# Causal attention with normalisation, then routed-expert state updates and refinement

A Trainium2 kernel in raw Bass, and a series of changes to it. Each change is traced through the code, then its result is given.

`attention` handles eight sequences of 512 tokens and 16 heads: TensorE forms scores by query for the row maxima and by key for the probabilities, using a ring of four PSUM banks for its main fills, and the normalised rows go to DRAM. `experts` then runs the stages of `FIRST`, `ROUND` and `LAST`, which give each sequence two control iterations (`it` 1 and 2) and one refinement (`it` 3), with the sequences taken in pairs. There TensorE fills a ring of two PSUM banks and three control slots of two banks each, ScalarE evaluates the activations, and VectorE and GpSimd do the elementwise work. Explicit semaphores order the engines: a `filled` count rises once per fill, and a `freed` count, starting at one, rises once per fill that has been read out.

## The inputs

The reference program's inputs, by name, type and shape:

~~~text
L0_attn_encodings: float32 [8, 512, 256]
L0_attn_attn_W: float32 [256, 768]
L0_attn_attn_b: float32 [768]
L0_attn_out_W: float32 [256, 256]
L0_attn_out_b: float32 [256]
L0_ffn_integration_weight: float32 [256]
L0_ffn_mu: float32 [256]
L0_ffn_router_w1: float32 [256, 64]
L0_ffn_router_b1: float32 [64]
L0_ffn_router_w2: float32 [64, 8]
L0_ffn_router_b2: float32 [8]
L0_ffn_halt_w1: float32 [256, 64]
L0_ffn_halt_b1: float32 [64]
L0_ffn_halt_w2: float32 [64, 1]
L0_ffn_halt_b2: float32 [1]
L0_ffn_expert_w1: float32 [8, 512, 64]
L0_ffn_expert_b1: float32 [8, 64]
L0_ffn_expert_w2: float32 [8, 64, 768]
L0_ffn_expert_b2: float32 [8, 768]
L0_ffn_shared_w1: float32 [512, 64]
L0_ffn_shared_b1: float32 [64]
L0_ffn_shared_w2: float32 [64, 768]
L0_ffn_shared_b2: float32 [768]
L0_ffn_shared_weight: float32 []
L0_ffn_refine_w1: float32 [256, 512]
L0_ffn_refine_b1: float32 [512]
L0_ffn_refine_w2: float32 [512, 256]
L0_ffn_refine_b2: float32 [256]
~~~

## The kernel

This version passes the check below. Parts that the changes do not touch are left out, as marked.

~~~python
from contextlib import ExitStack
import concourse.bass as bass
from concourse import mybir
ALU = mybir.AluOpType
ACT = mybir.ActivationFunctionType
AX = mybir.AxisListType
F32 = mybir.dt.float32
BF16 = mybir.dt.bfloat16
F16 = mybir.dt.float16
U32 = mybir.dt.uint32
P = 128
SEQS = 8
TOK = 512
NT = TOK // P
D = 256
KC = D // P
HEADS = 16
HS = D // HEADS
HPC = P // HS
STACK = 6 * HS
QK_SCALE = 1.0 / 4.0
VW = 32
NEG = -1.0e30
EPS = 1e-5
Q_PARTS = (0, 0, 0, 1, 1, 2)
K_PARTS = (0, 1, 2, 0, 1, 0)
E = 8
HID = 64
EC = E * HID // P
FC = EC + 1
HCOLS = FC * P
CTRL = 3 * D
RH = 2 * D
RC = RH // P
DT = 0.1
STREAMS = 3
# ... lines 37 to 39 left out
    def next(self):
        self.n += 1
        return self.before + self.n
    def end(self):
        assert self.n == self.per_round, (self.n, self.per_round)
NORM_STEPS = 6
# ... lines 46 to 72 left out
def rsqrt_guess(act, nc, n, sems, rnd):
# ... lines 74 to 77 left out
    nc.scalar.activation(n["rstd"][:], n["log"][:], ACT.Exp, scale=-0.5).then_inc(rstd_raw, 1)
def normalised(nc, out, res, n):
    for t in range(NT):
        last = nc.vector.tensor_scalar(out[:, t, :], res[:, t, :], n["mv"][:, t, 0:1], n["rstd"][:, t:t + 1],
                                       ALU.subtract, ALU.mult)
    return last
def attention(nc, encodings, attn_W, attn_b, out_W, out_b, parts_dram, normed_dram):
    with ExitStack() as ctx:
        def sb(name, shape, dt):
            return ctx.enter_context(nc.sbuf_tensor(name, shape, dt))
        primed = []
        def sem(name, start=0):
            s = ctx.enter_context(nc.semaphore(name))
            if start:
                primed.append((s, start))
            return s
        ps = ctx.enter_context(nc.psum_tensor("att_ps", [P, 8, 512], F32))
        MAIN, MAXIMA, OUTPUTS, TURNED = 4, 4, 6, 7
        wqk = sb("wqk", [P, KC, 2, D], F32)
        wv = sb("wv", [P, KC, D], F32)
        wo = sb("wo", [P, KC, D], F32)
        bias_row = sb("bias_row", [1, 2, D], F32)
        bias_qk = sb("bias_qk", [P, 4], F32)
        bias_v = sb("bias_v", [P, D], F32)
        bias_o = sb("bias_o", [P, D], F32)
        one = sb("one", [1, 2], F32)
        ident = sb("ident", [P, P], F32)
        identb = sb("identb", [P, P], BF16)
        mask_q = sb("mask_q", [P, P], BF16)
        mask_k = sb("mask_k", [P, P], BF16)
        x_in = [sb(f"x_in{p}", [P, NT, D], F32) for p in range(2)]
        xo = [sb(f"xo{p}", [P, NT, D], F32) for p in range(2)]
        xT = sb("xT", [P, KC, TOK], F32)
        qk32 = sb("qk32", [P, 4, TOK], F32)
        parts = sb("parts", [P, 3, 4, TOK], BF16)
        q_stack = [sb(f"q_stack{p}", [STACK + 2, HEADS, TOK], BF16) for p in range(2)]
# ... lines 114 to 139 left out
        stack_full = [[sem(f"stack_full{p}{m}") for m in range(2)] for p in range(2)]
        outputs_filled = sem("outputs_filled")
        turned_filled = sem("turned_filled")
        max_step = sem("max_step")
        max_ready = sem("max_ready", 1)
        max_rows_full = [sem(f"max_rows_full{p}") for p in range(2)]
        heads_ready = sem("heads_ready", 1)
        attn_step = sem("attn_step")
        attn_ready = sem("attn_ready", 1)
        res_ready = sem("res_ready")
        norm_step = sem("norm_step")
        norm_sems = (sem("var_ready"), sem("rstd_step"), sem("rstd_raw"))
        normed_ready = sem("normed_ready")
        normed_stored = sem("normed_stored", 1)
        PAIRS = HEADS // 2
        BLOCKS = 5
        MAX_USES = PAIRS * BLOCKS // 2
        MAX_AT = ((0, 1), (2,), (3,), (4,), (5,), (6,), (7,), ())
        WEIGHT_LOADS = KC * 3 + 5
        FRONT = ["x0", "x1", "q0", "q1", "k0", "k1", "v0", "v1"]
        TAIL = ["a0", "a1", "o0", "o1"]
        def fills(tail, front):
            names = []
            for j in range(PAIRS):
# ... lines 164 to 169 left out
        class Step:
            def __init__(self, b, half, p, uses, names):
                self.b, self.half, self.p, self.uses, self.names = b, half, p, uses, names
                self.tail, self.front = "a0" in names and "e00" in names, "x0" in names
            def spot(self, name):
                n = self.names.index(name)
                return n % MAIN, self.uses + n // MAIN
        FIRST = 2 * len(FRONT) // MAIN
        SECOND = FIRST + len(fills(False, True)) // MAIN
        FULL = len(fills(True, True)) // MAIN
# ... lines 180 to 182 left out
        def sequences(eng, front, maxima, step, tail):
            for b in range(2):
                front(Step(b - 2, -1, b, b * len(FRONT) // MAIN, FRONT))
            maxima(0, 0, 0)
            step(Step(0, 0, 0, FIRST, fills(False, True)), True)
            with eng.Fori(0, 2) as i:
                step(Step(2 * i + 1, i, 1, 2 * FULL * i + SECOND, fills(True, True)), True)
                step(Step(2 * i + 2, i + 1, 0, 2 * FULL * i + SECOND + FULL, fills(True, True)), True)
            step(Step(5, 2, 1, SECOND + 4 * FULL, fills(True, True)), True)
            step(Step(6, 3, 0, STEP_6, fills(True, False)), True)
            step(Step(7, 3, 1, STEP_7, fills(True, False)), False)
            tail(Step(8, 4, 0, STEP_8, TAIL))
# ... lines 195 to 198 left out
        def _(sp):
# ... lines 200 to 243 left out
            def tail(st):
                sp.wait_ge(normed_ready, st.b)
                sp.dma_start(normed_out[st.b - 1], normed[:]).then_inc(normed_stored, 16)
            def step(st, more):
                b, p = st.b, st.p
                if isinstance(b, int) and b == 0:
                    load_x(2, 0)
                if st.tail:
                    tail(st)
                if st.front and not (isinstance(b, int) and b == 5):
                    load_x(b + 3, 1 - p)
                if st.front:
                    store_parts(b + 2)
                    load_stacks(b + 2, p, 0)
                if more:
                    maxima(b + 1, 1 - p, 0)
                if st.front:
                    bank, use = st.spot("e74")
                    sp.wait_ge(main_filled[bank], use + 1)
                    load_stacks(b + 2, p, 1)
            sequences(sp, front, maxima, step, tail)
            sp.wait_ge(normed_stored, 16 * SEQS + 1)
        @block.gpsimd
        def _(pool):
            steps = Steps(0, 0)
            g = nc.gpsimd
            g.memset(ident[:], 1.0).then_inc(const_step, 1)
            pool.wait_ge(const_step, steps.next())
            g.affine_select(out=ident[:], in_=ident[:], compare_op=ALU.is_equal, fill=0.0,
                            base=0, pattern=[[-1, P]], channel_multiplier=1).then_inc(const_step, 1)
            pool.wait_ge(const_step, steps.next())
            g.tensor_copy(identb[:], ident[:]).then_inc(const_step, 1)
            pool.wait_ge(const_step, steps.next())
            for mask, step in ((mask_q, 1), (mask_k, -1)):
                g.memset(mask[:], 0.0).then_inc(const_step, 1)
                pool.wait_ge(const_step, steps.next())
                g.affine_select(out=mask[:], in_=mask[:], compare_op=ALU.is_ge, fill=NEG,
                                base=0, pattern=[[-step, P]], channel_multiplier=step).then_inc(const_step, 1)
                pool.wait_ge(const_step, steps.next())
            g.memset(neg_max[:, HEADS:, :], 0.0).then_inc(const_step, 1)
            pool.wait_ge(const_step, steps.next())
            g.memset(one[:], 1.0).then_inc(consts, 1)
            pool.wait_ge(consts, 1)
            for p in range(2):
                g.memset(values[p][:], 0.0).then_inc(const_step, 1)
                pool.wait_ge(const_step, steps.next())
                g.memset(values[p][:, :, :, HS:HS + 1], 1.0).then_inc(const_step, 1)
                pool.wait_ge(const_step, steps.next())
            g.memset(k_stack[0][STACK:STACK + 2, :, :], 1.0).then_inc(const_step, 1)
            pool.wait_ge(const_step, steps.next())
            g.memset(k_stack[1][STACK:STACK + 2, :, :], 1.0).then_inc(consts, 1)
            pool.wait_ge(consts, 2)
            pool.wait_ge(weights_in, 16 * WEIGHT_LOADS)
            def residual(b, p, nth):
                pool.wait_ge(x_full[p], 16 * (nth + 1))
                if not (isinstance(b, int) and b < 2):
                    pool.wait_ge(res_ready, b - 1)
                g.tensor_tensor(xo[p][:], x_in[p][:], bias_o[:].unsqueeze(1).to_broadcast([P, NT, D]),
                                ALU.add).then_inc(x_added, 1)
            residual(0, 0, 0)
            residual(1, 1, 0)
            with pool.Fori(1, SEQS // 2) as i:
                residual(2 * i, 0, i)
                residual(2 * i + 1, 1, i)
        @block.scalar
        def _(act):
            nc.scalar.preload_act_table_set("natural_log_exp_and_others")
            act.wait_ge(bias_ps, 1)
            nc.scalar.mul(bias_qk[:, 0:2], ps[:, OUTPUTS, 0:2], QK_SCALE)
            nc.scalar.copy(bias_qk[:, 2:4], ps[:, OUTPUTS, 2:4]).then_inc(bias_ok, 1)
            act.wait_ge(bias_ok, 1)
            def filled(st, name):
                bank, use = st.spot(name)
                act.wait_ge(main_filled[bank], use + 1)
                return ps[:, bank, :], main_freed[bank]
            def turn_x(st):
                src, free = filled(st, "x0")
                nc.scalar.copy(xT[:, 0, :], src).then_inc(free, 1)
            def project(st, kind):
                s = st.b + 2
                if kind == "q":
                    act.wait_ge(parts_ready, 2 * s + 1)
                    act.wait_ge(parts_stored, 96 * s + 1)
                scale = QK_SCALE if kind == "q" else 1.0
                for c in range(KC):
                    m = c + (0 if kind == "q" else KC)
                    src, free = filled(st, f"{kind}{c}")
                    nc.scalar.activation(qk32[:, m, :], src, ACT.Identity, bias=bias_qk[:, m:m + 1], scale=scale)
                    nc.scalar.activation(parts[:, 0, m, :], src, ACT.Identity, bias=bias_qk[:, m:m + 1],
                                         scale=scale).then_inc(free, 1)
            def front(st):
                turn_x(st)
                project(st, "q")
                project(st, "k")
            def maxima(s, p, nth):
                pass
            def heads(b, g):
# ... lines 341 to 374 left out
            def filled(st, name):
                bank, use = st.spot(name)
                dve.wait_ge(main_filled[bank], use + 1)
                return ps[:, bank, :], main_freed[bank]
# ... lines 379 to 412 left out
            def pair_maxima(s, pair):
                for u in range(BLOCKS):
                    k = BLOCKS * pair + u
                    dve.wait_ge(max_filled[k % 2], MAX_USES * s + k // 2 + 1)
                    bank, h = ps[:, MAXIMA + k % 2, :], 2 * pair + u // 3
                    if u in (0, 3):
                        last = row_max(neg_max[:, h, 3:4], bank)
                    elif u in (1, 4):
                        row_max(neg_max[:, h, 0:1], bank[:, 0:P])
                        last = row_max(neg_max[:, h, 2:3], bank[:, P:])
                    else:
                        last = row_max(neg_max[:, 2 * pair:2 * pair + 2, 1:2],
                                       bank.rearrange("p (a k) -> p a k", a=2))
                    last.then_inc(max_freed[k % 2], 1)
# ... lines 427 to 447 left out
            def residual(st):
                dve.wait_ge(x_added, st.b)
                for u in range(2):
                    src, free = filled(st, f"o{u}")
                    v.tensor_tensor(res[:, 2 * u:2 * u + 2, :], src.rearrange("p (t d) -> p t d", d=D),
                                    xo[1 - st.p][:, 2 * u:2 * u + 2, :], ALU.add).then_inc(free, 1)
                for u in range(2):
                    bank, use = st.spot(f"o{u}")
                    dve.wait_ge(main_freed[bank], use + 1 + 1)
                v.memset(norm["tmp"][:], 0.0).then_inc(res_ready, 1)
            def finish(st, steps):
                reciprocal_root(dve, nc, norm_step, steps, norm, norm_sems[2], st.b - 1)
                dve.wait_ge(normed_stored, 16 * (st.b - 1) + 1)
                normalised(nc, normed, res, norm).then_inc(normed_ready, 1)
# ... lines 462 to 500 left out
        def _(pe):
# ... lines 502 to 512 left out
            def freed(st, name):
                bank, use = st.spot(name)
                pe.wait_ge(main_freed[bank], use + 1 + 1)
# ... lines 516 to 524 left out
            def project(st, kind):
                if kind == "q":
                    freed(st, "x0")
                    freed(st, "x1")
                for m in range(KC):
                    dst, done = ring(st, f"{kind}{m}")
                    for c in range(KC):
                        last = t_.matmul(dst, wqk[:, c, 0 if kind == "q" else 1, m * P:(m + 1) * P],
                                         xT[:, c, :], start=(c == 0), stop=(c == KC - 1))
                    last.then_inc(done, 1)
# ... lines 535 to 543 left out
            def front(st):
# ... lines 545 to 547 left out
                project_rows(st, "v", xT, wv)
            def scores(out, stationary, moving, mask, at):
                t_.matmul(out, stationary, moving, start=True, stop=False)
                return t_.matmul(out[:, at:at + P], identb[:], mask, start=False, stop=True)
            def by_query(p, h, i, out):
                return scores(out, q_stack[p][0:STACK, h, i * P:(i + 1) * P], k_stack[p][0:STACK, h, 0:(i + 1) * P],
                              mask_q[:], i * P)
            def by_key(p, h, i, out):
                return scores(out, k_stack[p][:, h, i * P:(i + 1) * P], q_stack[p][:, h, i * P:TOK], mask_k[:], 0)
            def fill(kind, p, pair, u, bank, blocks):
                four, one_and_three, two = blocks
                h = 2 * pair + u // 3
                if u in (0, 3):
                    return kind(p, h, four, bank)
                if u in (1, 4):
                    for i, cols in one_and_three:
                        last = kind(p, h, i, bank[:, cols])
                    return last
                kind(p, 2 * pair, two, bank[:, 0:2 * P])
                return kind(p, 2 * pair + 1, two, bank[:, 2 * P:])
            def pair_maxima(s, p, nth, pair):
                if pair in (0, PAIRS // 2):
                    pe.wait_ge(stack_full[p][pair // (PAIRS // 2)], 16 * 12 * (nth + 1))
                for u in range(BLOCKS):
                    k = BLOCKS * pair + u
                    pe.wait_ge(max_freed[k % 2], MAX_USES * s + k // 2 + 1)
                    fill(by_query, p, pair, u, ps[:, MAXIMA + k % 2, :],
                         (3, ((0, slice(0, P)), (2, slice(P, 4 * P))), 1)).then_inc(max_filled[k % 2], 1)
            def turn_maxima(s):
                for k in range(2):
                    pe.wait_ge(max_freed[k], MAX_USES * (s + 1) + 1)
                if not (isinstance(s, int) and s == 0):
                    pe.wait_ge(attn_ready, 4 * (s - 1) + 2 + 1)
                t_.transpose(ps[:, TURNED, 0:P], neg_max[:].rearrange("p h t -> p (h t)"),
                             ident[:]).then_inc(turned_filled, 1)
            def maxima(s, p, nth):
                for pair in range(PAIRS):
                    pair_maxima(s, p, nth, pair)
                turn_maxima(s)
            def outputs(st, g, blocks):
                for u in range(BLOCKS):
                    freed(st, f"e{2 * g + 1}{u}")
                if 0 in blocks:
                    pe.wait_ge(heads_ready, 4 * st.b + g + 1)
                for i in blocks:
                    for j in range(4):
                        h, slot = 4 * g + j, (2 * g + j // 2) % 4
                        u0 = 3 * (j % 2)
                        src = {0: (u0, slice(0, TOK)), 1: (u0 + 1, slice(0, 3 * P)),
                               2: (2, slice((j % 2) * 2 * P, (j % 2 + 1) * 2 * P)),
                               3: (u0 + 1, slice(3 * P, TOK))}[i]
                        last = t_.matmul(ps[VW * j:VW * (j + 1), OUTPUTS, i * P:TOK], values[st.p][:, i, h, :],
                                         probs[:, slot, src[0], src[1]], start=(i == 0), stop=(i == NT - 1))
                return last
            def turn_heads(b, g, after_maxima):
                pe.wait_ge(heads_ready, 4 * b + g + 1 + 1)
                if after_maxima:
                    pe.wait_ge(max_ready, b + 2 + 1)
                else:
                    pe.wait_ge(attn_ready, 4 * b + g + 1)
                for t in range(NT):
                    last = t_.transpose(ps[:, TURNED, t * P:(t + 1) * P], heads_out[:, t * P:(t + 1) * P], ident[:])
                last.then_inc(turned_filled, 1)
# ... lines 611 to 613 left out
            def project_out(st):
                freed(st, "a0")
                freed(st, "a1")
                project_rows(st, "o", attnT, wo)
            def tail(st):
                turn_heads(st.b - 1, 3, False)
                turn_attn(st)
                project_out(st)
            def step(st, more):
                b, p = st.b, st.p
                pe.wait_ge(max_rows_full[p], 32 * (st.half + 1))
                for pair in range(PAIRS):
                    for u in range(BLOCKS):
                        dst, done = ring(st, f"e{pair}{u}")
                        fill(by_key, p, pair, u, dst,
                             (0, ((1, slice(0, 3 * P)), (3, slice(3 * P, TOK))), 2)).then_inc(done, 1)
                    if more:
                        for m in MAX_AT[pair]:
# ... lines 632 to 638 left out
                    if st.front and pair == 2:
                        turn_x(st)
                    if st.front and pair == 3:
                        project(st, "q")
                    if st.front and pair == 4:
                        project(st, "k")
                    if pair in (2, 4, 6):
                        outputs(st, pair // 2 - 1, (0, 1))
                    if pair in (3, 5, 7):
                        outputs(st, pair // 2 - 1, (2, 3)).then_inc(outputs_filled, 1)
                    if pair in (4, 6):
                        turn_heads(b, pair // 2 - 2, False)
                if more:
                    turn_maxima(b + 1)
                outputs(st, 3, (0, 1))
                turn_heads(b, 2, more)
                outputs(st, 3, (2, 3)).then_inc(outputs_filled, 1)
                if st.front:
                    project_rows(st, "v", xT, wv)
            sequences(pe, front, maxima, step, tail)
def experts(nc, w, normed_dram, out):
    with ExitStack() as ctx:
        def sb(name, shape, dt):
            return ctx.enter_context(nc.sbuf_tensor(name, shape, dt))
        primed = []
        def sem(name, start=0):
            s = ctx.enter_context(nc.semaphore(name))
            if start:
                primed.append((s, start))
            return s
        UPDATE_STEPS = {1: 3, 2: 5, 3: 0}
        DVE_STEPS = {1: 6 + EC, 2: 3 + EC, 3: 0}
        GROUPS, PAIR = SEQS, 2
        ps = ctx.enter_context(nc.psum_tensor("exp_ps", [P, 8, 512], F32))
        def ctrl_ps(s):
            return ps[:, 2 + 2 * s:4 + 2 * s, :].rearrange("p a n -> p (a n)")
# ... lines 675 to 778 left out
        FIRST = [(1, 0), (1, 1)]
        ROUND = [(2, 0), (2, 1), (3, 0), (1, 0), (3, 1), (1, 1)]
        LAST = [(2, 0), (2, 1), (3, 0), (3, 1)]
        ROUNDS = GROUPS // PAIR - 1
        FILLS = {1: ["x0", "x1", "rh", "h4", "logits", "h0", "onehot", "h1", "mask00", "mask10", "mask01", "mask11",
# ... lines 784 to 786 left out
        class Stage:
# ... lines 788 to 796 left out
            def kinds(self, *its):
                return self.before(lambda it: it in its)
            @property
            def controls(self):
                return self.kinds(1, 2)
            def slot_uses(self, s):
                return self.before(lambda it: NT if it < 3 else int(s < 2))
            def spot(self, what):
                n = sum(len(FILLS[it]) for it, _ in self.order[:self.at]) + FILLS[self.it].index(what)
                if self.i is None:
                    return n % 2, n // 2
                first, each = (sum(len(FILLS[it]) for it, _ in o) for o in (FIRST, ROUND))
                assert first % 2 == each % 2 == 0
                return n % 2, self.i * (each // 2) + (first // 2 + n // 2)
            @property
            def last_stage(self):
                if self.at:
                    return Stage(self.order, self.at - 1, self.i)
# ... lines 815 to 819 left out
            @property
            def next_stage(self):
                if self.at + 1 < len(self.order):
                    return Stage(self.order, self.at + 1, self.i)
                if self.order is FIRST:
                    return Stage(ROUND, 0, 0)
                return Stage(ROUND, 0, self.i + 1) if self.order is ROUND else None
            @property
            def ends_alone(self):
                return self.order is LAST and self.it == 3
        DVE_MASKS = (0,)
        def hs(it):
            return FC if it < 3 else RC
        SMALL = 2 + 1 + 2 + 4 + 4 + 1
        block = ctx.enter_context(nc.Block())
        x_dram = normed_dram.rearrange("s (t p) d -> s p t d", p=P)
        out_dram = out.rearrange("s (t p) d -> s p t d", p=P)
        stage = ctrl[:].rearrange("p t s n -> p (t s n)")
        at = 0
        def staged(shape):
            nonlocal at
            n = shape[0] * shape[1]
# ... lines 842 to 918 left out
        def _(pool):
# ... lines 920 to 931 left out
            pool.wait_ge(const_step, steps.next())
            gp_.memset(spread[:], 1.0).then_inc(const_step, 1)
            pool.wait_ge(const_step, steps.next())
            gp_.affine_select(out=spread[:], in_=spread[:], compare_op=ALU.is_equal, fill=0.0, base=0,
                              pattern=[[-2, EC], [-1, 2], [0, HID]], channel_multiplier=1).then_inc(const_step, 1)
            pool.wait_ge(const_step, steps.next())
            for e in range(E):
                gp_.memset(numbers[:, :, e:e + 1], float(e)).then_inc(const_step, 1)
                pool.wait_ge(const_step, steps.next())
            for g in range(PAIR):
                gp_.memset(onehotT[g][:], 0.0).then_inc(const_step, 1)
                pool.wait_ge(const_step, steps.next())
            gp_.memset(b2_parts[:], 0.0).then_inc(const_step, 1)
            pool.wait_ge(const_step, steps.next())
            gp_.memset(w2_shared_low[:], 0.0).then_inc(const_step, 1)
            pool.wait_ge(const_step, steps.next())
            gp_.memset(shared_h1[:], 1.0).then_inc(consts, 1)
            pool.wait_ge(consts, 2)
            pool.wait_ge(refine_in, 16 * 4)
            gp_.tensor_copy(rf1[:, 0], rf1_32).then_inc(refine_high, 1)
            pool.wait_ge(refine_high, 1)
            gp_.tensor_copy(rf2[:, 0], rf2_32).then_inc(refine_high, 1)
            pool.wait_ge(refine_high, 2)
            gp_.tensor_tensor(rf1[:, 1], rf1_32, rf1[:, 0], ALU.subtract).then_inc(refine_ready, 1)
            pool.wait_ge(refine_ready, 1)
            gp_.tensor_tensor(rf2[:, 1], rf2_32, rf2[:, 0], ALU.subtract).then_inc(refine_ready, 1)
            pool.wait_ge(refine_ready, 2)
            pool.wait_ge(small_in, 16 * SMALL)
            def keep_x1(st):
                bank, use = st.spot("x1")
                pool.wait_ge(ring_filled[bank], use + 1)
                gp_.tensor_tensor(x2[st.g][:], x1[st.g][:], x1[st.g][:], ALU.add).then_inc(x1_kept, 1)
            def residual(st):
                n = st.kinds(3)
                for u in range(2):
                    pool.wait_ge(ctrl_freed[u], st.slot_uses(u) + 1 + 1)
                gp_.tensor_tensor(res[:], res[:], iw[:].unsqueeze(1).to_broadcast([P, NT, D]),
                                  ALU.mult).then_inc(refine_step, 1)
                pool.wait_ge(refine_step, n + 1)
                pool.wait_ge(x1_kept, n + 1)
                gp_.tensor_tensor(res[:], res[:], x2[st.g][:], ALU.add).then_inc(res_ready, 1)
            def stage(st):
                n, g, last, nxt = st.controls, st.g, st.last_stage, st.next_stage
                if st.it == 3:
                    if st.ends_alone:
                        residual(st)
                    if nxt and nxt.it == 3:
                        keep_x1(nxt)
                    return
                if st.it == 1:
                    pool.wait_ge(x_full[g], 16 * (st.pair + 1))
                else:
                    pool.wait_ge(tile_done, NT * (n - 1) + NT)
                pool.wait_ge(spx_ready, NT * n + 1)
                src = x1 if st.it == 1 else x2
                gp_.tensor_tensor(xm[:], src[g][:], mu[:].unsqueeze(1).to_broadcast([P, NT, D]),
                                  ALU.subtract).then_inc(xm_ready, 1)
                pool.wait_ge(xm_ready, n + 1)
                if last and last.it == 3:
                    residual(last)
                for t in range(NT):
                    if t == 2 and nxt.it == 3:
                        keep_x1(nxt)
                    pool.wait_ge(ln_ready, NT * n + t + 1)
                    gp_.tensor_tensor(sp[:, t], sp[:, t], ctrl[:, t, :, D:2 * D], ALU.subtract).then_inc(pool_step, 1)
                    pool.wait_ge(pool_step, NT * n + t + 1)
                    gp_.tensor_tensor(sp[:, t], sp[:, t], xm[:, t, :].unsqueeze(1).to_broadcast([P, STREAMS, D]),
                                      ALU.mult).then_inc(spx_ready, 1)
            stages(pool, stage)
        @block.scalar
        def _(act):
            nc.scalar.preload_act_table_set("gelu_and_others")
            act.wait_ge(w1_in, 16 * (2 * KC + 1))
            nc.scalar.copy(w1[:, 0, :, 0:W1_COLS], w1_32)
            nc.scalar.copy(w1[:, 0, :, W1_COLS:], w1_32[:, :, E * HID:]).then_inc(w1_high, 1)
            act.wait_ge(small_in, 16 * SMALL)
            nc.scalar.activation(gate_t[:], gate_in[:], ACT.Tanh, scale=0.5).then_inc(gate_ready, 1)
            def filled(st, what):
                bank, use = st.spot(what)
                act.wait_ge(ring_filled[bank], use + 1)
                return ps[:, bank, :], ring_freed[bank]
            def transposed(st):
                g = st.g
                act.wait_ge(xlow_ready, st.kinds(1, 2, 3) + 1)
                for c in range(KC):
                    src, free = filled(st, f"x{c}")
                    nc.scalar.copy(xT32[:, c, :], src)
                    nc.scalar.copy(xTp[g][:, 0, c, :], src).then_inc(free, 1)
                if st.it == 2:
                    act.wait_ge(vlow_ready, st.kinds(2) + 1)
                    act.wait_ge(final_ready, st.kinds(3) + 1)
                    for c in range(KC):
                        src, free = filled(st, f"v{c}")
                        nc.scalar.copy(vT32[:, c, :], src)
                        nc.scalar.copy(vTp[g][:, 0, c, :], src).then_inc(free, 1)
            def gelu(st, c):
                bias = b1 if st.it < 3 else rf_b1
                src, free = filled(st, f"h{c}")
                nc.scalar.activation(g32[:, c, :], src, ACT.Gelu, bias=bias[:, c:c + 1])
                high = shared_hl[:] if c == EC else gp[:, 0, c, :]
                nc.scalar.activation(high, src, ACT.Gelu, bias=bias[:, c:c + 1]).then_inc(free, 1)
# ... lines 1033 to 1042 left out
            def tanhs(st, t):
                act.wait_ge(tile_done, NT * (st.controls - 1) + t + 1 + NT)
                for s in range(STREAMS):
                    act.wait_ge(ctrl_filled[s], st.slot_uses(s) + t + 1)
                    cols = slice(0, CTRL) if st.it == 2 else slice(D, CTRL)
                    width = CTRL if st.it == 2 else 2 * D
                    nc.scalar.activation(ctrl[:, t, s, cols], ctrl_ps(s)[:, 0:width], ACT.Tanh,
                                         scale=0.5).then_inc(tanh_done, 1)
            def stage(st):
# ... lines 1052 to 1056 left out
                if last and last.it == 3:
                    act.wait_ge(ctrl_filled[1], last.slot_uses(1) + 1)
                if it < 3:
                    gelu(st, EC)
# ... lines 1061 to 1063 left out
                else:
                    gelu(st, 0)
                for c in range(1, EC if it < 3 else RC):
                    gelu(st, c)
                    if it == 1:
                        for m in ((0, 1) if c == 1 else (c,)):
                            for k in range(1 if m in DVE_MASKS else 2):
                                src, free = filled(st, f"mask{k}{m}")
                                nc.scalar.copy(masks[g][:, k, m, :], src).then_inc(free, 1)
                if nxt and it == 3 and nxt.it < 3:
                    transposed(nxt)
                if last and last.it < 3:
                    softplus_logs(last, (2, 3))
                if it < 3:
                    tanhs(st, 0)
# ... lines 1079 to 1091 left out
            nc.scalar.copy(w2[:, 0], w2_32)
            nc.scalar.copy(w2_shared_top[:], w2s_32[:, 0, :]).then_inc(w2_high, 1)
            stages(act, stage)
        @block.vector
        def _(dve):
# ... lines 1097 to 1120 left out
            def filled(st, what):
                bank, use = st.spot(what)
                dve.wait_ge(ring_filled[bank], use + 1)
                return ps[:, bank, :], ring_freed[bank]
            def freed(st, what):
                bank, use = st.spot(what)
                dve.wait_ge(ring_freed[bank], use + 1 + 1)
            def low_parts(st):
                g = st.g
                freed(st, "x0")
                freed(st, "x1")
                v.tensor_tensor(xTp[g][:, 1], xT32[:], xTp[g][:, 0], ALU.subtract).then_inc(xlow_ready, 1)
                if st.it == 2:
                    freed(st, "v0")
                    freed(st, "v1")
                    v.tensor_tensor(vTp[g][:, 1], vT32[:], vTp[g][:, 0], ALU.subtract).then_inc(vlow_ready, 1)
# ... lines 1137 to 1162 left out
            def stream_weights(st, chain):
                it, g, n = st.it, st.g, st.controls
                dve.wait_ge(gates_done, n + 1)
                if it == 1:
                    v.tensor_scalar(weights[g][:, :, 1], gates_t[:, :, 0], 0.5, 0.5, ALU.mult, ALU.add)
                    v.tensor_scalar(weights[g][:, :, 2], gates_t[:, :, 0], -0.5, 0.5, ALU.mult,
                                    ALU.add).then_inc(dve_step, 1)
                    dve.wait_ge(dve_step, chain.next())
                    v.tensor_scalar(weights[g][:, :, 1:3], weights[g][:, :, 1:3], gate[:, 1:2], None, ALU.mult)
                    v.tensor_copy(weights[g][:, :, 0], gate[:, 0:1].to_broadcast([P, NT]))
                v.tensor_scalar(halt[:], gates_t[:, :, 1], -0.5, -0.5, ALU.mult, ALU.add).then_inc(dve_step, 1)
                dve.wait_ge(dve_step, chain.next())
                v.tensor_tensor(nw[g][:], weights[g][:], halt[:].unsqueeze(2).to_broadcast([P, NT, STREAMS]),
                                ALU.mult).then_inc(dve_step, 1)
                dve.wait_ge(dve_step, chain.next())
                v.tensor_scalar(nwx[g][:], nw[g][:], 0.5 * DT, None, ALU.mult).then_inc(weights_done, 1)
                dve.wait_ge(weights_done, n + 1)
            def hidden(st, chain):
# ... lines 1181 to 1189 left out
                for c in range(EC):
                    freed(st, f"h{c}")
                    v.tensor_tensor(gp[:, 1, c, :], g32[:, c, :], gp[:, 0, c, :], ALU.subtract).then_inc(dve_step, 1)
                    dve.wait_ge(dve_step, chain.next())
                    if it == 1:
                        freed(st, f"mask0{c}")
                        if c in DVE_MASKS:
                            src, free = filled(st, f"mask1{c}")
                            v.tensor_copy(masks[g][:, 1, c, :], src).then_inc(free, 1)
                        freed(st, f"mask1{c}")
                    for k in range(2):
                        last = v.tensor_tensor(routed[:, k, :, c, :], gp[:, :, c, :],
                                               masks[g][:, k, c, :].unsqueeze(1).to_broadcast([P, 2, TOK]), ALU.mult)
                    last.then_inc(h_ready, 1)
            def control(st, t):
                it, g, n = st.it, st.g, st.controls
                for s in range(STREAMS):
                    dve.wait_ge(tanh_done, STREAMS * (NT * n + t) + s + 1)
                    at_b = D if it == 2 else 0
                    v.tensor_scalar(sp[:, t, s, :], ctrl_ps(s)[:, at_b:at_b + D], 0.0, None,
                                    ALU.max).then_inc(ctrl_freed[s], 1)
                    b = ctrl[:, t, s, D:2 * D]
                    v.scalar_tensor_tensor(b, b, -1.0, b, ALU.mult, ALU.max).then_inc(abs_ready, 1)
            def update(st, t):
                it, g, n = st.it, st.g, st.controls
                steps = Steps(UPDATE_STEPS[it], t, st.before(lambda it: NT * UPDATE_STEPS[it]))
                a, gg = ctrl[:, t, :, 0:D], ctrl[:, t, :, 2 * D:]
                dve.wait_ge(spx_ready, NT * n + t + 1 + 1)
                if it == 2:
                    v.scalar_tensor_tensor(a, a, 1.0, vh[g][:, t, :].unsqueeze(1).to_broadcast(
                 [P, STREAMS, D]), ALU.add, ALU.mult).then_inc(update_step, 1)
                    dve.wait_ge(update_step, steps.next())
                    v.tensor_tensor(sp[:, t], sp[:, t], a, ALU.subtract).then_inc(update_step, 1)
                    dve.wait_ge(update_step, steps.next())
                v.scalar_tensor_tensor(gg, gg, 1.0, sp[:, t], ALU.add, ALU.mult).then_inc(update_step, 1)
                dve.wait_ge(update_step, steps.next())
                src = x1 if it == 1 else x2
                x_new, v_new = x2[g][:, t, :], vh[g][:, t, :]
                for s in range(STREAMS):
                    if it == 1:
                        if s == 0:
                            v.tensor_scalar(v_new, sp[:, t, s, :], nw[g][:, t, s:s + 1], None, ALU.mult)
                        else:
                            v.scalar_tensor_tensor(v_new, sp[:, t, s, :], nw[g][:, t, s:s + 1], v_new,
                                                   ALU.mult, ALU.add)
                    last = v.scalar_tensor_tensor(x_new, ctrl[:, t, s, 2 * D:], nwx[g][:, t, s:s + 1],
                                                  src[g][:, t, :] if s == 0 else x_new, ALU.mult, ALU.add)
                    if s < 2:
                        last.then_inc(update_step, 1)
                        dve.wait_ge(update_step, steps.next())
                last.then_inc(tile_done, 1)
            def halve(st, chain):
                g = st.g
                freed(st, "v1")
                v.tensor_scalar(vh[g][:], vh[g][:], 0.5, None, ALU.mult).then_inc(dve_step, 1)
                dve.wait_ge(dve_step, chain.next())
            def refined_hidden(st):
                for c in range(RC):
                    freed(st, f"h{c}")
                    v.tensor_tensor(gp[:, 1, c, :], g32[:, c, :], gp[:, 0, c, :], ALU.subtract).then_inc(h_ready, 1)
            def take_refined(st):
                for u in range(2):
                    s = slice(2 * u, 2 * u + 2)
                    dve.wait_ge(ctrl_filled[u], st.slot_uses(u) + 1)
                    v.tensor_tensor(res[:, s, :], ctrl_ps(u)[:, 0:2 * D].rearrange("p (t d) -> p t d", d=D),
                                    rf_b2[:].unsqueeze(1).to_broadcast([P, 2, D]), ALU.add).then_inc(ctrl_freed[u], 1)
            def refine_variance(st):
                n = st.kinds(3)
                dve.wait_ge(res_ready, n + 1)
                steps = Steps(NORM_STEPS, n)
                variance(dve, nc, norm_step, steps, res, norm, norm_sems[0])
                return steps
            def finish(st, steps):
                n = st.kinds(3)
                reciprocal_root(dve, nc, norm_step, steps, norm, norm_sems[2], n)
                dve.wait_ge(final_stored, 16 * n + 1)
                normalised(nc, final, res, norm).then_inc(final_ready, 1)
            def stage(st):
                it, g, last, nxt = st.it, st.g, st.last_stage, st.next_stage
                chain = Steps(DVE_STEPS[it], 0, st.before(lambda it: DVE_STEPS[it]))
                if it == 3:
                    refined_hidden(st)
                    if nxt and nxt.it < 3:
                        low_parts(nxt)
                        take_refined(st)
                    if st.ends_alone:
                        if last.it < 3:
                            update(last, 2)
                            update(last, 3)
                        if nxt:
                            low_parts(nxt)
                        take_refined(st)
                        finish(st, refine_variance(st))
                    return
                if it == 2:
                    halve(st, chain)
                route(st, chain)
                hidden(st, chain)
                refined = last if last and last.it == 3 else None
                stream_weights(st, chain)
                unfinished = refined.last_stage if refined else last
                for t in range(NT):
                    control(st, t)
                    if t == 0 and refined:
                        norm_steps = refine_variance(refined)
                    if t < 2:
                        if unfinished:
                            update(unfinished, t + 2)
                    else:
                        update(st, t - 2)
                    if t == 2:
# ... lines 1301 to 1312 left out
        def _(pe):
# ... lines 1314 to 1316 left out
            def ring(st, what):
                bank, use = st.spot(what)
                pe.wait_ge(ring_freed[bank], use + 1)
                return ps[:, bank, :], ring_filled[bank]
            def freed(st, what):
                bank, use = st.spot(what)
                pe.wait_ge(ring_freed[bank], use + 1 + 1)
            def transposes(st, name, src):
                for c in range(KC):
# ... lines 1326 to 1468 left out
def build(nc, args, out):
    a = dict(zip([n.replace("L0_", "") for n in _INS], args))
    parts_dram = nc.dram_tensor("parts_dram", [SEQS, 2, 3, 2, P, TOK], BF16).ap()
    normed_dram = nc.dram_tensor("normed_dram", [SEQS, TOK, D], F32).ap()
# ... lines 1473 to 1475 left out
_INS = ['L0_attn_encodings', 'L0_attn_attn_W', 'L0_attn_attn_b', 'L0_attn_out_W', 'L0_attn_out_b',
# ... lines 1477 to 1481 left out
def kernel(**inputs):
# ... lines 1483 to 1488 left out
    for name in _INS:
# ... lines 1490 to 1493 left out
        args.append(nc.dram_tensor(f"in_{name}", a.shape, _mybir.dt.from_np(a.dtype), kind="ExternalInput").ap())
    out = nc.dram_tensor("out_0", (SEQS, TOK, D), F32, kind="ExternalOutput").ap()
# ... lines 1496 to 1499 left out
~~~

## The check

Each version is built for the chip and then run in the instruction-level simulator with its race detector on. The run must end, and the outputs must be finite and agree with the reference within bounds. A version can fail by a data race (a PSUM bank conflict among them), a semaphore race, a deadlock, NaN or inf, wrong values, a read of memory that it has not written, or a refusal by the build. The simulator fills memory that was never written with NaN and refuses most reads of bytes that still belong to an earlier tile.

## Change 1, to the kernel above

~~~diff
--- before.py
+++ after.py
@@ -1067,9 +1067,8 @@
                     gelu(st, c)
                     if it == 1:
                         for m in ((0, 1) if c == 1 else (c,)):
-                            for k in range(1 if m in DVE_MASKS else 2):
-                                src, free = filled(st, f"mask{k}{m}")
-                                nc.scalar.copy(masks[g][:, k, m, :], src).then_inc(free, 1)
+                            src, free = filled(st, f"mask0{m}")
+                            nc.scalar.copy(masks[g][:, 0, m, :], src).then_inc(free, 1)
                 if nxt and it == 3 and nxt.it < 3:
                     transposed(nxt)
                 if last and last.it < 3:
~~~

ScalarE now copies only the `mask0{m}` fills into `masks`, and VectorE's `hidden` with `DVE_MASKS = (0,)` stays as it was. Two things are to be checked: whether every `mask1{c}` fill is still copied into `masks[g][:, 1, c, :]` before the `routed` product reads it, and whether `ring_freed` still receives one increment per fill, as `freed` and TensorE's `ring` count.

`FILLS[1]` holds `mask10` at index 9 and `mask11` at index 11, which in the first stage are uses 4 and 5 of bank 1. ScalarE's new lines copy `mask0{m}` only. VectorE's `hidden` copies `mask1{c}` under `if c in DVE_MASKS`, which is c = 0 alone. With `EC` equal to 4, the fills `mask11`, `mask12` and `mask13` have lost their copy, and those parts of `masks[g][:, 1]` stay unwritten.

Each lost copy also carried its fill's `then_inc(free, 1)`. The waits `use + 1` in `ring` and `use + 1 + 1` in `freed` count from a start value of one, so after uses 0 to 4 `ring_freed[1]` stands at 6. VectorE at c = 1 stops in `freed(st, f"mask1{c}")`, which asks for 7. TensorE's next fill of bank 1, use 6, asks for the same 7 in `ring`. Any further increment would have to follow that fill, so neither engine moves, and ScalarE starves behind TensorE. The `routed` product stands after VectorE's wait, so the unwritten mask is never read: the version deadlocks.

Verdict: it deadlocks.

Result: the version deadlocked.

~~~text
DeadlockException: Deadlock detected!
simulate(): machine quiescent with 40 timeline(s) still parked — deadlock:
  core 0 I-12320: parked on SemWait { wait: SyncWait { sync_type: semaphore, id: 184, ant_name: Some("x1_kept"), wait_mode: sem_ge_reg, wait_value: None, wait_reg: Some("SP_tmp_6094") }, receive_overhead_ns: 0 }
  core 0 I-6194: parked on SemWait { wait: SyncWait { sync_type: semaphore, id: 181, ant_name: Some("ln_ready"), wait_mode: sem_ge_imm, wait_value: Some(1), wait_reg: None }, receive_overhead_ns: 35 }
  core 0 I-6196: parked on DeviceAcquire { device: Engine { engine: Pool, component: WAIT_STAGE }, role: OTHER, parts: DeviceParts { mask: 65535, mode: 0 } }
  core 0 I-6198: parked on DeviceAcquire { device: Engine { engine: Pool, component: WAIT_STAGE }, role: OTHER, parts: DeviceParts { mask: 65535, mode: 0 } }
[cut]
~~~

## Change 2, to the kernel above

~~~diff
--- before.py
+++ after.py
@@ -101,10 +101,10 @@
         bias_v = sb("bias_v", [P, D], F32)
         bias_o = sb("bias_o", [P, D], F32)
         one = sb("one", [1, 2], F32)
+        unused = sb("unused", [P, 2], F32)
         ident = sb("ident", [P, P], F32)
         identb = sb("identb", [P, P], BF16)
         mask_q = sb("mask_q", [P, P], BF16)
-        mask_k = sb("mask_k", [P, P], BF16)
         x_in = [sb(f"x_in{p}", [P, NT, D], F32) for p in range(2)]
         xo = [sb(f"xo{p}", [P, NT, D], F32) for p in range(2)]
         xT = sb("xT", [P, KC, TOK], F32)
@@ -143,6 +143,7 @@
         max_step = sem("max_step")
         max_ready = sem("max_ready", 1)
         max_rows_full = [sem(f"max_rows_full{p}") for p in range(2)]
+        probs_masked = sem("probs_masked", 1)
         heads_ready = sem("heads_ready", 1)
         attn_step = sem("attn_step")
         attn_ready = sem("attn_ready", 1)
@@ -274,13 +275,14 @@
             pool.wait_ge(const_step, steps.next())
             g.tensor_copy(identb[:], ident[:]).then_inc(const_step, 1)
             pool.wait_ge(const_step, steps.next())
-            for mask, step in ((mask_q, 1), (mask_k, -1)):
-                g.memset(mask[:], 0.0).then_inc(const_step, 1)
-                pool.wait_ge(const_step, steps.next())
-                g.affine_select(out=mask[:], in_=mask[:], compare_op=ALU.is_ge, fill=NEG,
-                                base=0, pattern=[[-step, P]], channel_multiplier=step).then_inc(const_step, 1)
-                pool.wait_ge(const_step, steps.next())
+            g.memset(mask_q[:], 0.0).then_inc(const_step, 1)
+            pool.wait_ge(const_step, steps.next())
+            g.affine_select(out=mask_q[:], in_=mask_q[:], compare_op=ALU.is_ge, fill=NEG,
+                            base=0, pattern=[[-1, P]], channel_multiplier=1).then_inc(const_step, 1)
+            pool.wait_ge(const_step, steps.next())
             g.memset(neg_max[:, HEADS:, :], 0.0).then_inc(const_step, 1)
+            pool.wait_ge(const_step, steps.next())
+            g.memset(unused[:], 0.0).then_inc(const_step, 1)
             pool.wait_ge(const_step, steps.next())
             g.memset(one[:], 1.0).then_inc(consts, 1)
             pool.wait_ge(consts, 1)
@@ -300,11 +302,25 @@
                     pool.wait_ge(res_ready, b - 1)
                 g.tensor_tensor(xo[p][:], x_in[p][:], bias_o[:].unsqueeze(1).to_broadcast([P, NT, D]),
                                 ALU.add).then_inc(x_added, 1)
+            def mask_probs(st, pair):
+                pool.wait_ge(probs_masked, 4 * (PAIRS * st.b + pair) + 1)
+                for u in range(BLOCKS):
+                    bank, use = st.spot(f"e{pair}{u}")
+                    pool.wait_ge(main_freed[bank], use + 1 + 1)
+                g.tensor_tensor(unused[:, 0:1], unused[:, 1:2], unused[:, 1:2], ALU.add)
+                buffer = probs[:, pair % 4]
+                for blocks in (buffer[:, :, 0:P], buffer[:, 1:5:3, 3 * P:], buffer[:, 2:3, 2 * P:3 * P]):
+                    g.affine_select(out=blocks, in_=blocks, compare_op=ALU.is_ge, fill=0.0, base=0,
+                                    pattern=[[0, blocks.shape[1]], [1, P]],
+                                    channel_multiplier=-1).then_inc(probs_masked, 1)
+            def step(st, more):
+                for pair in range(PAIRS):
+                    mask_probs(st, pair)
+                    if st.tail and more and pair == 3:
+                        residual(st.b + 1, 1 - st.p, st.half + st.p)
             residual(0, 0, 0)
             residual(1, 1, 0)
-            with pool.Fori(1, SEQS // 2) as i:
-                residual(2 * i, 0, i)
-                residual(2 * i + 1, 1, i)
+            sequences(pool, lambda st: None, lambda s, p, nth: None, step, lambda st: None)
         @block.scalar
         def _(act):
             nc.scalar.preload_act_table_set("natural_log_exp_and_others")
@@ -553,7 +569,8 @@
                 return scores(out, q_stack[p][0:STACK, h, i * P:(i + 1) * P], k_stack[p][0:STACK, h, 0:(i + 1) * P],
                               mask_q[:], i * P)
             def by_key(p, h, i, out):
-                return scores(out, k_stack[p][:, h, i * P:(i + 1) * P], q_stack[p][:, h, i * P:TOK], mask_k[:], 0)
+                return t_.matmul(out, k_stack[p][:, h, i * P:(i + 1) * P], q_stack[p][:, h, i * P:TOK],
+                                 start=True, stop=True)
             def fill(kind, p, pair, u, bank, blocks):
                 four, one_and_three, two = blocks
                 h = 2 * pair + u // 3
@@ -585,8 +602,7 @@
                     pair_maxima(s, p, nth, pair)
                 turn_maxima(s)
             def outputs(st, g, blocks):
-                for u in range(BLOCKS):
-                    freed(st, f"e{2 * g + 1}{u}")
+                pe.wait_ge(probs_masked, 4 * (PAIRS * st.b + 2 * g + 2) + 1)
                 if 0 in blocks:
                     pe.wait_ge(heads_ready, 4 * st.b + g + 1)
                 for i in blocks:
@@ -642,10 +658,8 @@
                         project(st, "q")
                     if st.front and pair == 4:
                         project(st, "k")
-                    if pair in (2, 4, 6):
-                        outputs(st, pair // 2 - 1, (0, 1))
                     if pair in (3, 5, 7):
-                        outputs(st, pair // 2 - 1, (2, 3)).then_inc(outputs_filled, 1)
+                        outputs(st, pair // 2 - 1, range(NT)).then_inc(outputs_filled, 1)
                     if pair in (4, 6):
                         turn_heads(b, pair // 2 - 2, False)
                 if more:
~~~

The causal masking of the by-key scores moves from a `mask_k` matmul to GpSimd's `mask_probs`, which zeroes blocks of `probs`, and `outputs` now waits on `probs_masked`. Two things are to be checked: whether the `affine_select` blocks cover every diagonal block of `probs`, and whether the increments each `mask_probs` call gives `probs_masked` add up to the counts that `mask_probs` and `outputs` wait for.

In `by_key`, block i has keys from `i * P` as rows and queries from `i * P` as columns, so its diagonal is its first 128 columns. `fill` puts block 0 in u = 0 and 3, blocks 1 and 3 at columns 0 and 3P of u = 1 and 4, and block 2 of the two heads at columns 0 and 2P of u = 2. That makes eight diagonals per pair. The three views of `buffer` hold five, two and one of them, so the coverage is complete.

`probs_masked` starts at 1. Only the three `affine_select` calls carry `then_inc(probs_masked, 1)`; the `tensor_tensor` on `unused` carries none. Pair 0 waits for 1 and leaves 4. Pair 1 waits for `4 * (PAIRS * st.b + pair) + 1`, which is 5. The semaphore is new and GpSimd alone raises it after its start value, so GpSimd waits there for itself.

At pair 3 TensorE enters `outputs` for g = 0, which asks for 9, and stops as well. `outputs_filled` never gets its first increment, so whoever waits for the head outputs stops too, and the version deadlocks.

Verdict: it deadlocks.

Result: the version deadlocked.

~~~text
DeadlockException: Deadlock detected!
simulate(): machine quiescent with 26 timeline(s) still parked — deadlock:
  core 0 I-1262: parked on SemWait { wait: SyncWait { sync_type: semaphore, id: 127, ant_name: Some("outputs_filled"), wait_mode: sem_ge_imm, wait_value: Some(1), wait_reg: None }, receive_overhead_ns: 8 }
  core 0 I-1264: parked on DeviceAcquire { device: Engine { engine: Activation, component: WAIT_STAGE }, role: OTHER, parts: DeviceParts { mask: 65535, mode: 0 } }
  core 0 I-1266: parked on DeviceAcquire { device: Engine { engine: Activation, component: WAIT_STAGE }, role: OTHER, parts: DeviceParts { mask: 65535, mode: 0 } }
  core 0 I-1268: parked on DeviceAcquire { device: Engine { engine: Activation, component: WAIT_STAGE }, role: OTHER, parts: DeviceParts { mask: 65535, mode: 0 } }
[cut]
~~~

## Change 3, to the kernel above

~~~diff
--- before.py
+++ after.py
@@ -1067,9 +1067,8 @@
                     gelu(st, c)
                     if it == 1:
                         for m in ((0, 1) if c == 1 else (c,)):
-                            for k in range(1 if m in DVE_MASKS else 2):
-                                src, free = filled(st, f"mask{k}{m}")
-                                nc.scalar.copy(masks[g][:, k, m, :], src).then_inc(free, 1)
+                            src, free = filled(st, f"mask0{m}")
+                            nc.scalar.copy(masks[g][:, 0, m, :], src).then_inc(free, 1)
                 if nxt and it == 3 and nxt.it < 3:
                     transposed(nxt)
                 if last and last.it < 3:
@@ -1193,9 +1192,8 @@
                     dve.wait_ge(dve_step, chain.next())
                     if it == 1:
                         freed(st, f"mask0{c}")
-                        if c in DVE_MASKS:
-                            src, free = filled(st, f"mask1{c}")
-                            v.tensor_copy(masks[g][:, 1, c, :], src).then_inc(free, 1)
+                        src, free = filled(st, f"mask1{c}")
+                        v.tensor_copy(masks[g][:, 1, c, :], src).then_inc(free, 1)
                         freed(st, f"mask1{c}")
                     for k in range(2):
                         last = v.tensor_tensor(routed[:, k, :, c, :], gp[:, :, c, :],
~~~

The copies of all `mask1` fills into `masks` go to VectorE's `hidden`, and ScalarE keeps only the `mask0` fills. Two things are to be checked: whether each `mask1{c}` fill is copied once, with one `ring_freed` increment, before `routed` uses it, and whether the waits of ScalarE, VectorE and TensorE on the two ring banks can all be met in the new order.

For `it == 1`, `hidden` now runs `filled(st, f"mask1{c}")` and the `tensor_copy` for every c from 0 to 3, while ScalarE's loop takes only `mask0{m}`. Each `mask1` fill thus has one copy and one increment. In the first stage `mask11` is use 5 of bank 1: its copy raises `ring_freed[1]` from 6 to 7, and `freed(st, f"mask1{c}")` waits for 7 before `routed` reads the mask. Earlier `routed` reads are VectorE's own, and the Trainium skill's page "PSUM — Partial Sum Buffer" calls its queue strict FIFO, so VectorE's wait on `dve_step` ahead of the copy, for its own later subtraction into `gp`, covers them.

VectorE copies at the very point where it already waited for `mask1{c}` to be freed, so TensorE's fill never needed VectorE beyond it. Reaching that point takes `h{c}` and `mask0{c}`, which ScalarE frees before the place of its removed copy. `mask10`, already VectorE's, had to be freed before `mask11` could fill bank 1, so VectorE was inside `hidden` by then. ScalarE only loses waits, and the counts per bank are unchanged, so `ring` is always satisfied.

Verdict: it passes the check.

Result: the version passed the check.

## Change 4, to the kernel above

~~~diff
--- before.py
+++ after.py
@@ -1271,7 +1271,6 @@
                     refined_hidden(st)
                     if nxt and nxt.it < 3:
                         low_parts(nxt)
-                        take_refined(st)
                     if st.ends_alone:
                         if last.it < 3:
                             update(last, 2)
~~~

The call `take_refined(st)` is removed from the branch of VectorE's `stage` where a refinement is followed by a control stage. Two things are to be checked: whether every refinement's `ctrl_ps` result still reaches `res` before GpSimd's `residual` uses it, and whether `ctrl_freed` still receives every increment that `slot_uses` counts for the waits on it.

In `ROUND`, `(3, 0)` and `(3, 1)` are each followed by a stage with `it` 1, so both take the branch `if nxt and nxt.it < 3:`, which now runs `low_parts(nxt)` alone. The other printed call of `take_refined` stands under `ends_alone`, true only in `LAST`. `ROUNDS` is 3, so six of the eight refinements never bring `ctrl_ps` into `res`.

`take_refined` also gave `ctrl_freed[0]` and `ctrl_freed[1]` one increment each, and `slot_uses` counts `int(s < 2)` for a refinement. Before the first round's `(1, 0)`, slot 0 has had 16 control uses and one refinement use. `ctrl_freed[0]` is its start value 1 plus 16, so 17, while reusing the slot takes 18.

TensorE therefore holds back the next fill. VectorE's next increment is in `control(st, 0)`, behind `tanh_done` at 3 * 16 + 1 = 49. ScalarE's `tanhs` gives that only after `ctrl_filled[0]` reaches 17 + 0 + 1 = 18, which is TensorE's withheld fill. The circle is closed. GpSimd's `residual` also waits for 18, so the missing data in `res` is never read first.

Verdict: it deadlocks.

Result: the version deadlocked.

~~~text
DeadlockException: Deadlock detected!
simulate(): machine quiescent with 15 timeline(s) still parked — deadlock:
  Core 0: PE waits for DVE, DVE waits for ACT, ACT waits for PE.
  The program has branches, so an instruction said to be still to come may never run.
  Core 0: PE is stuck at I-10826 (Matmult, kernel.py:1411): ctrl_freed0 (Sem169) is 17 and must be >= 18. DVE I-7934 (TensorScalarPtr, kernel.py:1209) adds 1 on each pass of its loop, and DVE is stuck in that loop at I-8474; 25 more instructions would add to it.
  Core 0: DVE is stuck at I-8474 (TensorScalarPtr, kernel.py:1209): tanh_done (Sem179) is 48 and must be >= 49. ACT I-
~~~

## Change 5, to the kernel above

~~~diff
--- before.py
+++ after.py
@@ -101,10 +101,10 @@
         bias_v = sb("bias_v", [P, D], F32)
         bias_o = sb("bias_o", [P, D], F32)
         one = sb("one", [1, 2], F32)
+        unused = sb("unused", [P, 2], F32)
         ident = sb("ident", [P, P], F32)
         identb = sb("identb", [P, P], BF16)
         mask_q = sb("mask_q", [P, P], BF16)
-        mask_k = sb("mask_k", [P, P], BF16)
         x_in = [sb(f"x_in{p}", [P, NT, D], F32) for p in range(2)]
         xo = [sb(f"xo{p}", [P, NT, D], F32) for p in range(2)]
         xT = sb("xT", [P, KC, TOK], F32)
@@ -143,6 +143,7 @@
         max_step = sem("max_step")
         max_ready = sem("max_ready", 1)
         max_rows_full = [sem(f"max_rows_full{p}") for p in range(2)]
+        probs_masked = sem("probs_masked", 1)
         heads_ready = sem("heads_ready", 1)
         attn_step = sem("attn_step")
         attn_ready = sem("attn_ready", 1)
@@ -274,7 +275,7 @@
             pool.wait_ge(const_step, steps.next())
             g.tensor_copy(identb[:], ident[:]).then_inc(const_step, 1)
             pool.wait_ge(const_step, steps.next())
-            for mask, step in ((mask_q, 1), (mask_k, -1)):
+            for mask, step in ((mask_q, 1),):
                 g.memset(mask[:], 0.0).then_inc(const_step, 1)
                 pool.wait_ge(const_step, steps.next())
                 g.affine_select(out=mask[:], in_=mask[:], compare_op=ALU.is_ge, fill=NEG,
@@ -300,11 +301,25 @@
                     pool.wait_ge(res_ready, b - 1)
                 g.tensor_tensor(xo[p][:], x_in[p][:], bias_o[:].unsqueeze(1).to_broadcast([P, NT, D]),
                                 ALU.add).then_inc(x_added, 1)
+            def mask_probs(st, pair):
+                pool.wait_ge(probs_masked, 4 * (PAIRS * st.b + pair) + 1)
+                for u in range(BLOCKS):
+                    bank, use = st.spot(f"e{pair}{u}")
+                    pool.wait_ge(main_freed[bank], use + 1 + 1)
+                g.tensor_tensor(unused[:, 0:1], unused[:, 1:2], unused[:, 1:2], ALU.add).then_inc(probs_masked, 1)
+                buffer = probs[:, pair % 4]
+                for blocks in (buffer[:, :, 0:P], buffer[:, 1:5:3, 3 * P:], buffer[:, 2:3, 2 * P:3 * P]):
+                    g.affine_select(out=blocks, in_=blocks, compare_op=ALU.is_ge, fill=0.0, base=0,
+                                    pattern=[[0, blocks.shape[1]], [1, P]],
+                                    channel_multiplier=-1).then_inc(probs_masked, 1)
+            def step(st, more):
+                for pair in range(PAIRS):
+                    mask_probs(st, pair)
+                    if st.tail and more and pair == 3:
+                        residual(st.b + 1, 1 - st.p, st.half + st.p)
             residual(0, 0, 0)
             residual(1, 1, 0)
-            with pool.Fori(1, SEQS // 2) as i:
-                residual(2 * i, 0, i)
-                residual(2 * i + 1, 1, i)
+            sequences(pool, lambda st: None, lambda s, p, nth: None, step, lambda st: None)
         @block.scalar
         def _(act):
             nc.scalar.preload_act_table_set("natural_log_exp_and_others")
@@ -553,7 +568,8 @@
                 return scores(out, q_stack[p][0:STACK, h, i * P:(i + 1) * P], k_stack[p][0:STACK, h, 0:(i + 1) * P],
                               mask_q[:], i * P)
             def by_key(p, h, i, out):
-                return scores(out, k_stack[p][:, h, i * P:(i + 1) * P], q_stack[p][:, h, i * P:TOK], mask_k[:], 0)
+                return t_.matmul(out, k_stack[p][:, h, i * P:(i + 1) * P], q_stack[p][:, h, i * P:TOK],
+                                 start=True, stop=True)
             def fill(kind, p, pair, u, bank, blocks):
                 four, one_and_three, two = blocks
                 h = 2 * pair + u // 3
@@ -585,8 +601,7 @@
                     pair_maxima(s, p, nth, pair)
                 turn_maxima(s)
             def outputs(st, g, blocks):
-                for u in range(BLOCKS):
-                    freed(st, f"e{2 * g + 1}{u}")
+                pe.wait_ge(probs_masked, 4 * (PAIRS * st.b + 2 * g + 2) + 1)
                 if 0 in blocks:
                     pe.wait_ge(heads_ready, 4 * st.b + g + 1)
                 for i in blocks:
@@ -642,10 +657,8 @@
                         project(st, "q")
                     if st.front and pair == 4:
                         project(st, "k")
-                    if pair in (2, 4, 6):
-                        outputs(st, pair // 2 - 1, (0, 1))
                     if pair in (3, 5, 7):
-                        outputs(st, pair // 2 - 1, (2, 3)).then_inc(outputs_filled, 1)
+                        outputs(st, pair // 2 - 1, range(NT)).then_inc(outputs_filled, 1)
                     if pair in (4, 6):
                         turn_heads(b, pair // 2 - 2, False)
                 if more:
~~~

The by-key causal mask moves from a `mask_k` matmul to GpSimd's `mask_probs`, which adds columns of a new `unused` tile and zeroes blocks of `probs`, and `outputs` waits on `probs_masked`. Two things are to be checked: whether the increments of `probs_masked` per pair match the counts waited for, and whether every element that `mask_probs` reads, in `unused` and `probs`, has been written first.

`probs_masked` starts at 1, and each `mask_probs` call raises it four times: once from the `tensor_tensor` and three times from the `affine_select` calls. The call for pair k, counted over all sequences, waits for 4k + 1, which is what the calls before it leave. `outputs` for g = 0 waits for 9, the value after pairs 0 and 1. These counts match.

For `probs`, GpSimd first waits for `main_freed` of the pair's five `e` fills, the signal on which the old `outputs` relied before reading the same buffer. For `unused`, the line `unused = sb("unused", [P, 2], F32)` only allocates. GpSimd's setup goes from the `memset` of `neg_max[:, HEADS:, :]` to that of `one[:]` without touching it.

The `tensor_tensor` writes `unused[:, 0:1]` and reads `unused[:, 1:2]` as both inputs. Column 1 has no writer, so the first call, pair 0 of sequence 0, reads 128 values that were never written, before any `affine_select` on `probs`. The sum lands in column 0, which the diff never reads, so no output depends on it; the simulator refuses the read.

Verdict: it reads memory that it has not written, or goes out of bounds.

Result: the version read memory that it had not written, or went out of bounds.

~~~text
RuntimeError: Attempt to read data for sbuf tensor unused (id: 14) accessed memory that's uninitialized
~~~
